# A change to a kernel

A Trainium2 kernel in raw Bass. Each change is traced through the code before it is run; then its result is given, and at the end why.

## The inputs

From the reference program:

~~~python
kernel_name = 'mk_macaron_d1_jaxref_r4_9d5a06'
~~~

The reference program's inputs, by name, type and shape:

~~~text
L0_attn_x: float32 [4, 1024, 256]
L0_attn_lnq_s: float32 [256]
L0_attn_lnq_b: float32 [256]
L0_attn_Wq: float32 [256, 1024]
L0_attn_bq: float32 [1024]
L0_attn_lnk_s: float32 [256]
L0_attn_lnk_b: float32 [256]
L0_attn_Wk: float32 [256, 1024]
L0_attn_bk: float32 [1024]
L0_attn_lnv_s: float32 [256]
L0_attn_lnv_b: float32 [256]
L0_attn_Wv: float32 [256, 1024]
L0_attn_bv: float32 [1024]
L0_attn_Wo: float32 [1024, 256]
L0_attn_bo: float32 [256]
L0_attn_lnm_s: float32 [256]
L0_attn_lnm_b: float32 [256]
L0_attn_W1: float32 [256, 512]
L0_attn_b1: float32 [512]
L0_attn_W2: float32 [512, 256]
L0_attn_b2: float32 [256]
L0_ffn_gate_W: float32 [256, 8]
L0_ffn_W1: float32 [8, 256, 128]
L0_ffn_b1: float32 [8, 128]
L0_ffn_W2: float32 [8, 128, 256]
L0_ffn_b2: float32 [8, 256]
L0_ffn_Ws1: float32 [256, 128]
L0_ffn_bs1: float32 [128]
L0_ffn_Ws2: float32 [128, 256]
L0_ffn_bs2: float32 [256]
L0_ffn_route_scale: float32 []
~~~

## The kernel

This version passes the check below. Parts that the changes do not touch are left out, as marked.

~~~python
from contextlib import ExitStack
import numpy as np
import concourse.bass as bass
from concourse import mybir
F32 = mybir.dt.float32
F32R = mybir.dt.float32r
U32 = mybir.dt.uint32
ALU = mybir.AluOpType
ACT = mybir.ActivationFunctionType
AX = mybir.AxisListType
P = 128
B, S, D = 4, 1024, 256
TOK = B * S
H, HD = 16, 64
AHD = H * HD
E, HID = 8, 128
NE = E + 1
MH = 2 * D
DC = D // P
BT = 512
# ... lines 21 to 29 left out
class Room:
    def __init__(self, start, kb):
        self.at, self.end = SBUF_AT + start * 1024 // 32 * 32, SBUF_AT + (start + kb) * 1024
    def skip(self, kb):
        self.at += kb * 1024
    def take(self, shape):
# ... lines 36 to 38 left out
        at = self.at
        self.at = at + (n + 31) // 32 * 32
# ... lines 41 to 44 left out
        self.small = Room(0, 3)
# ... lines 46 to 48 left out
        self.first = Room(57, 48)
        self.wide = Room(105, 64)
        self.rows = Room(169, 16)
        self.tail = Room(185, 20)
        self.kept = Room(205, 2)
# ... lines 54 to 56 left out
        self.kept = {}
        self.ffn = self.att = self.mlp = None
WHOLE = []
class Bank:
    def __init__(self, nc, ctx, tag):
        self.nc, self.ctx, self.tag = nc, ctx, tag
    def sb(self, name, shape, dt=F32, room=None):
        if room is not None:
            return self.nc.alloc_sbuf_tensor_at(f"{self.tag}_{name}", shape, dt, offset=room.take(shape))
        return self.ctx.enter_context(self.nc.sbuf_tensor(f"{self.tag}_{name}", shape, dt))
    def ps(self, name, shape, bank=None):
        if bank is not None:
            self.nc.psum_base = bank
            t = self.nc.alloc_psum_tensor(f"{self.tag}_{name}", shape, F32)
            self.nc.psum_base = 0
            return t
        return self.ctx.enter_context(self.nc.psum_tensor(f"{self.tag}_{name}", shape, F32))
    def sem(self, name):
# ... lines 75 to 80 stand in the diff
    whole = WHOLE[-1]
    kept = whole.kept
    rooms = Rooms()
    m = Bank(nc, whole.ctx, tag)
    if tail:
        ident = m.sb("ident", [P, P], room=rooms.kept)
        b2s = m.sb("b2s", [P, D], F32R, room=rooms.kept)
        mhalf = m.sb("mhalf", [P, NT], room=rooms.kept)
        b1 = m.sb("b1", [P, NE], room=rooms.small)
        gwp = m.sb("gwp", [P, DC, 2, E], F32R, room=rooms.small)
        rsc = m.sb("rsc", [P, 1], room=rooms.small)
        iota = m.sb("iota", [P, E], room=rooms.small)
        ebase = m.sb("ebase", [P, NT * E], room=rooms.small)
        bias = m.sb("bias", [P, PAIRS, 3], room=rooms.small)
        w1_kept = nc.dram_tensor("w1_kept", (P, 2, DC * NE * HID), F32, kind="Internal").ap()
        w2_kept = nc.dram_tensor("w2_kept", (P, 2, NE * D), F32, kind="Internal").ap()
        sel_kept = nc.dram_tensor("sel_kept", (P, E * P), F32, kind="Internal").ap()
        kept.update(ident=ident, b2s=b2s, mhalf=mhalf, b1=b1, gwp=gwp, rsc=rsc, iota=iota, ebase=ebase, bias=bias,
                    w1=w1_kept, w2=w2_kept, sel=sel_kept, small=rooms.small.at, last=rooms.kept.at)
        sel_in = m.sb("sel_in", [P, E * P], room=rooms.loads)
        w1_in = m.sb("w1_in", [P, DC * NE * HID], room=rooms.loads)
        w2_in = m.sb("w2_in", [P, NE * D], room=rooms.loads)
        xin = m.sb("xin", [P, 2, NT, D], room=rooms.xin)
        w2p = m.sb("w2p", [P, 2, NE * D], F32R, room=rooms.second)
        gated = m.sb("gated", [P, 3, BT], room=rooms.second)
        w1p = m.sb("w1p", [P, 2, DC * NE * HID], F32R, room=rooms.first)
        xT = m.sb("xT", [P, 2, DC, 2, BT], F32R, room=rooms.first)
        sel = m.sb("sel", [P, E * P], F32R, room=rooms.first)
        xn = m.sb("xn", [P, NT, D], room=rooms.first)
        gpad = m.sb("gpad", [P, NT, P], room=rooms.first)
        gst = m.sb("gst", [P, 2, BT], F32R, room=rooms.first)
# ... lines 112 to 119 stand in the diff
        zn = m.sb("zn", [P, NT, D], room=rooms.tail)
        zT = m.sb("zT", [P, DC, 2, BT], F32R, room=rooms.tail)
# ... lines 122 to 128 stand in the diff
        zmv = m.sb("zmv", [P, NT, 2], room=rooms.small)
        zrs = m.sb("zrs", [P, NT], room=rooms.small)
        zshift = m.sb("zshift", [P, NT], room=rooms.small)
        HID_BANK, GBC_BANK, ACC_BANK, AUX_BANK = 0, 2, 4, 6
    else:
        rooms.small.at = kept["small"]
        rooms.tail.skip(4)
        rooms.first.skip(16)
        ident, b2s, mhalf, b1, gwp = (kept[x] for x in ("ident", "b2s", "mhalf", "b1", "gwp"))
        rsc, iota, ebase = (kept[x] for x in ("rsc", "iota", "ebase"))
        w1p = m.sb("w1p", [P, 2, DC * NE * HID], F32R, room=rooms.loads)
        w2p = m.sb("w2p", [P, 2, NE * D], F32R, room=rooms.wide)
        xres = m.sb("xres", [P, NT, D], room=rooms.wide)
        res = m.sb("res", [P, NT, D], room=rooms.wide)
        sel = m.sb("sel", [P, E * P], F32R, room=rooms.tail)
        gpad = m.sb("gpad", [P, NT, P], room=rooms.tail)
# ... lines 145 to 151 left out
        HID_BANK, GBC_BANK, ACC_BANK, AUX_BANK = 2, 0, 6, 4
# ... lines 153 to 156 left out
    nl = m.sb("nl", [P, NT, E], room=rooms.small)
# ... lines 158 to 161 left out
    wt = m.sb("wt", [P, NT, TOP], room=rooms.small)
    ws = m.sb("ws", [P, NT], room=rooms.small)
    ga = m.sb("ga", [P, NT, E], room=rooms.small)
    gb_ = m.sb("gb_", [P, NT, E], room=rooms.small)
    ghi = m.sb("ghi", [P, NT, E], F32R, room=rooms.small)
    hid = m.ps("hid", [P, 2, BT], HID_BANK)
    gbc = m.ps("gbc", [P, 2, BT], GBC_BANK)
    acc = m.ps("acc", [P, NT, D], ACC_BANK)
    aux = m.ps("aux", [P, 2, BT], AUX_BANK)
# ... lines 171 to 182 stand in the diff
        return (e - 1) % NE
    QKV_AT = {(True, 3): ((0, 0),), (True, 5): ((0, 1),), (True, 8): ((1, 0), (1, 1)),
              (False, 0): ((2, 0),), (False, 1): ((2, 1),)}
# ... lines 186 to 193 left out
    def on_sync(sp):
        def first_loads():
            sp.dma_start(xin[:, 0], rows_of(src, 0)).then_inc(s["x_in"], 16)
# ... lines 197 to 215 stand in the diff
            sp.wait_ge(s["w1_lo"], 1)
            sp.dma_start(kept["w1"], w1p[:].bitcast(F32)).then_inc(s["kept"], 16)
            sp.dma_start(kept["sel"], sel[:].bitcast(F32)).then_inc(s["kept"], 16)
            sp.wait_ge(s["w2_lo"], 1)
            sp.dma_start(kept["w2"], w2p[:].bitcast(F32)).then_inc(s["kept"], 16)
        def weights_back():
            sp.wait_ge(whole.ffn_sems["kept"], 48)
            sp.dma_start(w1p[:].bitcast(F32), kept["w1"]).then_inc(s["w1_back"], 16)
            sp.dma_start(sel[:].bitcast(F32), kept["sel"]).then_inc(s["w1_back"], 16)
        def second_back():
            sp.dma_start(w2p[:].bitcast(F32), kept["w2"]).then_inc(s["w2_back"], 16)
# ... lines 227 to 234 left out
        def store_zT(i, to):
            sp.wait_ge(s["zT_lo"], (i + 2) * DC)
            sp.dma_start(to, zT[:].bitcast(F32).rearrange("p c k t -> p (c k) t")).then_inc(s["zT_out"], 16)
        def zT_rows(i):
            return tail["zT"][bass.ds(i, 1)].rearrange("n p c k t -> p (n c k) t")
        def store_rows(i, to):
            sp.wait_ge(s["res"], i * 2 + 2)
            sp.dma_start(to, res[:]).then_inc(s["res_out"], 16)
        def store_z(i, to):
            sp.wait_ge(s["z"], i + 1)
            sp.dma_start(to, zz[:]).then_inc(s["z_out"], 16)
        def body(i, par):
# ... lines 247 to 250 left out
            if has(i, -1):
                to = rows_of(dst, fixed(i - 1))
# ... lines 253 to 267 left out
        def store_qkv(k):
            sp.wait_ge(s["qkv_lo"], (k + 1) * DC)
            sp.dma_start(tail["w_split"][k], qkv_s[:].bitcast(F32)).then_inc(s["qkv_out"], 16)
# ... lines 271 to 293 left out
        return dict(store_zT_ahead=lambda: store_zT(NB - 2, zT_rows(NB - 2)),
                    store_rows=lambda: store_rows(NB - 1, rows_of(dst, NB - 1)),
                    store_z=lambda: store_z(NB - 1, rows_of(tail["z"], NB - 1)),
                    store_zT=lambda: store_zT(NB - 1, zT_rows(NB - 1)))
    def on_scalar(act):
        def normalise(to, x, rstd, shift_, counted):
            for t in range(NT):
                o = act.activation(to[:, t], x[:, t], ACT.Identity, bias=shift_[:, t:t + 1], scale=rstd[:, t:t + 1])
            o.then_inc(counted, 1)
        def z_norm(i):
            act.wait_ge(s["z_rstd"], i * 2 + 1)
            act.wait_ge(s["z_out"], i * 16 + 16)
            normalise(zz, res, zrs, zshift, s["z"])
        def zn_norm(i):
            act.wait_ge(s["z_rstd"], i * 2 + 2)
# ... lines 309 to 318 stand in the diff
            for c in range(DC):
                act.wait_ge(s["xT_ps"], i * DC + c + 1)
                act.activation(xT[:, par, c, 0], aux[:, c], ACT.Identity).then_inc(s["xT_hi"], 1)
        def zt_hi(i, c, ps):
            act.wait_ge(s["zT_ps"], i * DC + c + 1)
            if c == 0:
                act.wait_ge(s["zT_out"], i * 16 + 16)
            act.activation(zT[:, c, 0], ps, ACT.Identity).then_inc(s["zT_hi"], 1)
        def hi(i, e, first):
            if e >= 3 or not first:
                act.wait_ge(s["out"], i * NE + e - 2)
            if shared(e):
                act.wait_ge(s["gelu"], i * NE + e + 1)
                from_ = act_out
            else:
                act.wait_ge(s["gated"], i * E + e)
                from_ = gated
            act.activation(hp[:, e % 3, 0], from_[:, e % 3], ACT.Identity).then_inc(s["h_hi"], 1)
        def body(i, par, first, last):
            for e in range(NE):
                act.wait_ge(s["hid"], i * NE + e + 1)
                if e >= 3 or not first:
                    act.wait_ge(s["h_lo"], i * NE + e - 2)
                act.activation(act_out[:, e % 3], hid[:, (par + e) % 2], ACT.Gelu,
                               bias=b1[:, weights_of(e):weights_of(e) + 1]).then_inc(s["gelu"], 1)
# ... lines 344 to 356 left out
                if tail and (first or last):
                    for k, c in QKV_AT.get((first, e), ()):
                        qkv_hi(k, c)
# ... lines 360 to 376 stand in the diff
        over_blocks(act, body)
        hi(NB - 1, E, False)
        return dict(z_norm=lambda: z_norm(NB - 1), zn_norm=lambda: zn_norm(NB - 1),
                    zt_hi=lambda c, ps: zt_hi(NB - 1, c, ps))
    def on_gpsimd(pool):
        def first_fills():
            pool.memset(b2_in[:], 0.0).then_inc(s["zeroed"], 1)
            pool.memset(mhalf[:], -0.5)
            pool.memset(ebase[:], E_NUM)
# ... lines 386 to 392 stand in the diff
            stand_alone(pool, turns)
            if minus_mean is not None:
                pool.tensor_scalar(minus_mean[:], stats[:, :, 0], -1.0, 0.0, ALU.mult, ALU.add)
            pool.tensor_scalar(rstd[:], stats[:, :, 1], EPS, None, ALU.add).then_inc(veps, 1)
# ... lines 397 to 400 left out
        def z_rstds(i, which):
            n = i * 2 + which + 1
            rstds(zmv, s["z_stats"], zrs, s["z_veps"], s["z_rs"], n, zshift)
            pool.wait_ge(s["z_rs"], n)
            pool.tensor_tensor(zshift[:], zshift[:], zrs[:], ALU.mult).then_inc(s["z_rstd"], 1)
        def expneg(i):
# ... lines 407 to 413 stand in the diff
                z_rstds(i - 1, 0)
            if not last:
# ... lines 416 to 426 stand in the diff
        return dict(z_rstds=lambda which: z_rstds(NB - 1, which))
    def on_vector(dve):
        def norm_stats(x, t6, out, bn, stats, nbn):
# ... lines 430 to 448 left out
        def xt_lo(i, par):
            for c in range(DC):
                dve.wait_ge(s["xT_hi"], i * DC + c + 1)
                dve.tensor_tensor(xT[:, par, c, 1], aux[:, c], xT[:, par, c, 0].bitcast(F32),
                                  ALU.subtract).then_inc(s["xT_lo"], 1)
        def neg_logits(i):
            ps = aux[:, 0, 0:NT * 2 * E].rearrange("p (t k e) -> p t k e", t=NT, k=2)
            dve.wait_ge(s["logits"], i + 1)
            dve.tensor_scalar(gl[:], ps[:, :, 1], -1.0, None, ALU.mult).then_inc(s["gate"], 1)
            dve.wait_ge(s["gate"], i * GC + 1)
            dve.scalar_tensor_tensor(out=nl[:], in0=ps[:, :, 0], scalar=-1.0, in1=gl[:],
                                     op0=ALU.mult, op1=ALU.add).then_inc(s["neg"], 1)
# ... lines 461 to 467 left out
        def choices(i):
            link = linker(i * GC + 1)
            dve.wait_ge(s["expneg"], i + 1)
# ... lines 471 to 481 left out
        def gates(i):
# ... lines 483 to 489 left out
            places = iota[:].unsqueeze(1).broadcast_to([P, NT, E])
            dve.tensor_tensor(ga[:], places, idf[:, :, 0:1].broadcast_to([P, NT, E]), ALU.is_equal)
            link(dve.tensor_tensor(gb_[:], places, idf[:, :, 1:2].broadcast_to([P, NT, E]), ALU.is_equal))
            dve.tensor_tensor(ga[:], ga[:], wt[:, :, 0:1].broadcast_to([P, NT, E]), ALU.mult)
            link(dve.tensor_tensor(gb_[:], gb_[:], wt[:, :, 1:2].broadcast_to([P, NT, E]), ALU.mult))
            link(dve.tensor_tensor(ga[:], ga[:], gb_[:], ALU.add))
            dve.tensor_copy(ghi[:], ga[:]).then_inc(s["gate"], 1)
# ... lines 497 to 503 stand in the diff
            dve.tensor_copy(gst[:, par], aux[:, 0]).then_inc(s["gst"], 1)
        def gating(i, e):
            dve.wait_ge(s["gelu"], i * NE + e + 1)
            dve.wait_ge(s["gbc"], i * E + e)
            dve.tensor_tensor(gated[:, e % 3], gbc[:, (e - 1) % 2], act_out[:, e % 3],
                              ALU.mult).then_inc(s["gated"], 1)
        def lo(i, e):
            dve.wait_ge(s["h_hi"], i * NE + e + 1)
            from_ = act_out if shared(e) else gated
            dve.tensor_tensor(hp[:, e % 3, 1], from_[:, e % 3], hp[:, e % 3, 0].bitcast(F32),
                              ALU.subtract).then_inc(s["h_lo"], 1)
        def result(i):
            dve.wait_ge(s["out"], i * NE + NE)
            dve.wait_ge(s["xres"], i * 16 + 16)
            dve.wait_ge(s["res_out"], i * 16 + 16)
            for h in range(2):
                t = slice(2 * h, 2 * h + 2)
                dve.scalar_tensor_tensor(out=res[:, t], in0=acc[:, t], scalar=0.5,
                                         in1=xres[:, t], op0=ALU.mult, op1=ALU.add).then_inc(s["res"], 1)
        def z_stats(i):
            dve.wait_ge(s["res"], i * 2 + 2)
            norm_stats(res, zst6, zmv, s["z_bn"], s["z_stats"], i * 2 + 1)
        def zz_stats(i):
            dve.wait_ge(s["z"], i + 1)
            norm_stats(zz, zst6, zmv, s["z_bn"], s["z_stats"], i * 2 + 2)
        def qkv_lo(k, c):
            dve.wait_ge(s["qkv_hi"], k * DC + c + 1)
            dve.scalar_tensor_tensor(out=qkv_s[:, c, 1], in0=qkv_in[:, k, c], scalar=ln[:, k, c, 0:1],
                                     in1=qkv_s[:, c, 0].bitcast(F32), op0=ALU.mult, op1=ALU.subtract)\
                .then_inc(s["qkv_lo"], 1)
# ... lines 534 to 546 stand in the diff
            x_stats(0, 0)
            x_norm(0, 0, True)
            dve.wait_ge(s["gw_hi"], 1)
            dve.tensor_tensor(gwp[:, :, 1, :], gw_in[:].rearrange("p (c e) -> p c e", c=DC),
                              gwp[:, :, 0, :].bitcast(F32), ALU.subtract).then_inc(s["gw_lo"], 1)
            xt_lo(0, 0)
# ... lines 553 to 569 stand in the diff
                choices(0)
                gates(0)
            whole.mlp["vector"](dve, dict(x_stats=lambda: x_stats(0, 0), x_norm=lambda: x_norm(0, 0, True),
                                          xt_lo=lambda: xt_lo(0, 0), neg_logits=lambda: neg_logits(0), gates=gates_ahead))
        def body(i, par, first, last):
            for e in range(NE):
# ... lines 576 to 578 left out
                    result(i - 1)
                if e > 0:
                    lo(i, e - 1)
                elif not first:
# ... lines 583 to 588 stand in the diff
                    if e == 1:
                        x_norm(i + 1, 1 - par, False)
                    if e == 2:
# ... lines 592 to 594 left out
                if tail and not first:
                    if e == 3:
                        z_stats(i - 1)
# ... lines 598 to 601 left out
                        choices(i + 1)
                    if e == 8:
                        gates(i + 1)
# ... lines 605 to 614 stand in the diff
                    for k, c in QKV_AT.get((first, e), ()):
                        qkv_lo(k, c)
        over_blocks(dve, body)
# ... lines 618 to 623 stand in the diff
            pe.wait_ge(ready, i + 1)
            for c in range(DC):
                for t in range(NT):
                    o = pe.transpose(aux[:, c, t * P:(t + 1) * P], from_[:, t, c * P:(c + 1) * P], ident[:])
# ... lines 628 to 640 left out
        def gates_up(i):
            pe.wait_ge(s["gpad"], i + 1)
# ... lines 643 to 646 left out
        def first_layer(i, e, par, first):
            if e >= 2 or not first:
                pe.wait_ge(s["gelu"], i * NE + e - 1)
            n = 0
            x = weights_of(e)
            for c in range(DC):
                for a, b in PARTS:
                    o = pe.matmul(hid[:, (par + e) % 2], w1p[:, a, (c * NE + x) * HID:(c * NE + x + 1) * HID],
                                  xT[:, par, c, b], start=(n == 0), stop=(n == 5))
                    n += 1
            o.then_inc(s["hid"], 1)
        def gate(i, e, par, first):
            if shared(e):
# ... lines 660 to 665 stand in the diff
                pe.wait_ge(s["gated"], i * E + e - 2)
            pe.matmul(gbc[:, (e - 1) % 2], sel[:, (e - 1) * P:e * P], gst[:, par],
                      start=True, stop=True).then_inc(s["gbc"], 1)
        def second_layer(i, e, par, first):
            if e == 0:
                if first and tail:
                    pe.wait_ge(s["w2_lo"], 1)
                    pe.wait_ge(s["b2_stack"], 1)
# ... lines 674 to 676 left out
                for t in range(NT):
                    if not first and t % 2 == 0:
                        pe.wait_ge(s["res"], i * 2 - 1 + t // 2)
                    pe.matmul(acc[:, t], gst[:, par, t * P:(t + 1) * P], b2s[:],
                              start=(t % 2 == 0), stop=False, skip_group_check=True)
            pe.wait_ge(s["h_lo"], i * NE + e + 1)
            x = weights_of(e)
            for t in range(NT):
                for a, b in PARTS:
                    o = pe.matmul(acc[:, t], hp[:, e % 3, a, t * P:(t + 1) * P],
# ... lines 687 to 696 stand in the diff
                    second_layer(i, e - 2, par, first)
                elif not first:
                    second_layer(i - 1, E - 1 + e, 1 - par, False)
                if e == 0 and not first:
                    if tail:
                        pe.wait_ge(s["zT_lo"], (i - 1) * DC + 1)
# ... lines 703 to 708 left out
                if e == 8 and tail and not first:
                    if not last:
                        pe.wait_ge(s["neg"], i + 2)
                    transposes(i - 1, zn, s["zn"], s["zT_ps"])
        if tail:
            pe.wait_ge(s["gate_in"], 64)
# ... lines 715 to 728 stand in the diff
            pe.wait_ge(s["w1_back"], 32)
        over_blocks(pe, body)
        second_layer(NB - 1, E - 1, 1, False)
        second_layer(NB - 1, E, 1, False)
        def zT_up(c, ps):
            if c == 0:
                pe.wait_ge(s["zn"], NB)
# ... lines 736 to 742 stand in the diff
        return
    with WHOLE.pop().ctx as ctx:
        block = ctx.enter_context(nc.Block())
        @block.sync
        def _(sp):
            on_sync(sp)
        @block.scalar
        def _(act):
            on_scalar(act)
        @block.gpsimd
        def _(pool):
            on_gpsimd(pool)
        @block.vector
        def _(dve):
            on_vector(dve)
        @block.tensor
        def _(pe):
            on_tensor(pe)
def attention_phase(nc, turns, tag, w, zT, w_split, bias, att):
    PAIRS = AHD // P
# ... lines 763 to 770 left out
    kept = whole.kept
    f = whole.ffn_sems
    m = Bank(nc, whole.ctx, tag)
    rooms = Rooms()
    rooms.kept.at = kept["last"]
# ... lines 776 to 782 left out
    staged = m.sb("staged", [P, 2, BT], room=rooms.xin)
# ... lines 784 to 792 left out
    ov = m.ps("ov", [P, BT], 1)
    tr = m.ps("tr", [P, 2, BT], 2)
    sc = m.ps("sc", [P, 2, S], 4)
    kept.update(last=rooms.kept.at, pj=pj)
# ... lines 797 to 854 left out
    def on_sync(sp, ahead):
        rest = whole.ffn["sync"](sp)
# ... lines 857 to 880 left out
        def store(it, slot, pairs):
            b, hp = pair_of(it, slot)
            to = att[bass.ds(fixed(hp), 1), :, bass.ds(fixed(b * S), S)].rearrange("g p t -> p (g t)")
# ... lines 884 to 936 left out
        sp.wait_ge(s["att_out"], 16 * B * PAIRS)
# ... lines 938 to 942 left out
        sp.wait_ge(f["z_out"], NB * 16 + 16)
# ... lines 944 to 955 left out
    def on_scalar(act, ahead):
        rest = whole.ffn["scalar"](act)
# ... lines 958 to 960 left out
        def stage(kind, n, slot, g, start):
# ... lines 962 to 968 left out
            else:
                stand_alone(act, turns)
                o = act.activation(staged[:, slot], bank_of(n, start)[:], ACT.Identity,
                                   bias=bias_of(slice(0, P), g, "QK".index(kind)))
            o.then_inc(s["staged"], 1)
        for n, (kind, part) in enumerate(FIRST):
            stage(kind, n, n % 2, 0, True)
        def body(it, first, last):
            for k in steps(last):
                tile = it * ITER + k - LAG
                v = finished_at(k, first)
                if v:
                    vslot, vhead, blk, _ = v
                    r = rows_of_head(vhead)
                    n = it * BLOCKS + blk
# ... lines 984 to 989 stand in the diff
                    g = (2 * it + blk // 4) % PAIRS
                    act.activation(ao[r, vslot, blk % 2], ov[r], ACT.Identity,
                                   bias=bias_of(r, g, 2))\
# ... lines 993 to 1000 left out
                if not last:
# ... lines 1002 to 1005 left out
                    if piece_at(it, k):
                        kind, _, n, slot = piece_at(it, k)
# ... lines 1008 to 1017 left out
    def on_gpsimd(pool, ahead):
        rest = whole.ffn["gpsimd"](pool)
        def v_parts(slot, t):
            to = (v_s[:, 0] if slot == 0 else v_b[:])[:, 2 * t:2 * t + 2]
            return to[:, :, 0::3], to[:, :, 1:3]
        def values_hi(part, n, slot, nv):
            from_ = staged[:, slot].rearrange("p (t s h f) -> p t s h f", t=2, s=2, h=2)
            pool.wait_ge(s["staged"], n + 1)
# ... lines 1026 to 1029 left out
        def values_lo(part, n, slot, nv):
            from_ = staged[:, slot].rearrange("p (t s h f) -> p t s h f", t=2, s=2, h=2)
# ... lines 1032 to 1037 left out
        def heads_hi(kind, part, n, slot, pair_slot, nqk):
            (x0, x1), hi, _ = parts_of(kind, part, slot, pair_slot)
            pool.wait_ge(s["staged"], n + 1)
            stand_alone(pool, turns)
            pool.tensor_scalar(hi[0], x0, 1.0, 1.0, ALU.mult, ALU.mult).then_inc(s["head0_hi"], 1)
            pool.tensor_scalar(hi[1], x1, 1.0, 1.0, ALU.mult, ALU.mult).then_inc(s["head1_hi"], 1)
            pool.wait_ge(s["head1_hi"], nqk + 1)
        def heads_lo(kind, part, n, slot, pair_slot):
            (x0, x1), hi, lo = parts_of(kind, part, slot, pair_slot)
            pool.tensor_tensor(lo[0], x0, hi[0].bitcast(F32), ALU.subtract)
            pool.tensor_tensor(lo[1], x1, hi[1].bitcast(F32), ALU.subtract).then_inc(s["split"], 1)
            pool.wait_ge(s["split"], n + 1)
        for n, (kind, part) in enumerate(FIRST):
# ... lines 1051 to 1058 left out
        def normalise(u, k):
            pool.wait_ge(s["rden"], u + 1)
            stand_alone(pool, turns)
            pool.tensor_scalar(pr[:, k % NP], pr[:, k % NP], rden[:, k % NP:k % NP + 1], 1.0,
                               ALU.mult, ALU.mult).then_inc(s["normed"], 1)
# ... lines 1064 to 1072 left out
        def body(it, first, last):
            for k in steps(last):
# ... lines 1075 to 1077 left out
                if v and v[2] % 4 == 3:
                    pool.wait_ge(s["ov_read"], it * BLOCKS + v[2] + 1)
                    pool.wait_ge(s["half"], it * BLOCKS + v[2] + 1)
                    pool.tensor_tensor(ao[:, v[0]], ao[:, v[0]], half[:], ALU.add).then_inc(s["att"], 1)
# ... lines 1082 to 1095 left out
    def on_vector(dve, ahead):
        rest = whole.ffn["vector"](dve)
        for n, (kind, part) in enumerate(FIRST):
# ... lines 1099 to 1106 left out
        def body(it, first, last):
            for k in steps(last):
                u = it * ITER + k
                v = finished_at(k, first)
                if v:
                    _, vhead, blk, _ = v
# ... lines 1113 to 1119 left out
                if not last:
                    dve.wait_ge(s["sc"], u + 1)
                    if k % QT == 0:
                        dve.tensor_scalar(sc[0:1, k % 2, S - 1:S], sc[0:1, k % 2, S - 1:S], MASK, None,
                                          ALU.add).then_inc(s["masked"], 1)
# ... lines 1125 to 1131 left out
                if transposes_at(k, first, last):
                    t = (k - LAG) % ITER
                    for part in range(2):
                        dve.wait_ge(s["tr_hi"], 2 * (u - LAG) + part + 1)
                        to = pT[:, (t // 4) % 2, :, 4 * part:4 * part + 4, (t % 4) * P:(t % 4 + 1) * P]
                        dve.tensor_tensor(to[:, 1], tr[:, part].rearrange("p (t q) -> p t q", t=4),
                                          to[:, 0].bitcast(F32), ALU.subtract).then_inc(s["tr_lo"], 1)
                if ends(it) and k == STEPS + 6:
                    ahead["b1"]()
                if last and 2 < k < 5:
# ... lines 1142 to 1147 stand in the diff
    def on_tensor(pe, ahead):
        rest = whole.ffn["tensor"](pe)
        PARTS = ((0, 0), (0, 1), (1, 0))
        def project(kind, part, n, start):
            bank = bank_of(n, start)
            if not start:
                pe.wait_ge(s["staged"], n)
            elif n >= 2:
                pe.wait_ge(s["staged"], n - 1)
# ... lines 1157 to 1176 left out
        for n, (kind, part) in enumerate(FIRST):
# ... lines 1178 to 1180 left out
        def body(it, first, last):
            for k in steps(last):
# ... lines 1183 to 1215 left out
                if v and not (last and v[2] >= 0):
                    vslot, vhead, blk, q = v
                    if q == 0:
                        pe.wait_ge(s["tr_lo"], 2 * (u - LAG))
                        if blk == 0 and first:
                            pe.wait_ge(s["split"], before(it, 4))
                            pe.wait_ge(f["zT_lo"], (NB + 1) * DC)
                        elif blk == 0:
                            pe.wait_ge(s["split"], before(it, 0))
                        if blk == 4:
                            pe.wait_ge(s["v_in"], it * 16 + 16)
# ... lines 1227 to 1236 left out
                if not last and piece_at(it, k):
                    kind, part, n, _ = piece_at(it, k)
                    if kind == "K" and part == 0:
                        pe.wait_ge(s["wqk_in"], it * 64 + (k // STEPS) * 32 + 64)
                        if k >= STEPS:
                            pe.wait_ge(s["z_in"], it * 32 + 64)
                    if kind == "V" and part == 0:
                        pe.wait_ge(s["wv_in"], it * 16 + 32)
# ... lines 1245 to 1251 stand in the diff
        over_iterations(pe, body)
    whole.att = dict(sync=on_sync, scalar=on_scalar, gpsimd=on_gpsimd, vector=on_vector, tensor=on_tensor)
    whole.att_sems = s
def mlp_phase(nc, turns, tag, w, att, z, x1, x2):
    PAIRS = AHD // P
    HP = PAIRS // 2
    HC = MH // P
    PARTS = ((0, 0), (0, 1), (1, 0))
    whole = WHOLE[-1]
    kept = whole.kept
    f, a = whole.ffn_sems, whole.att_sems
    m = Bank(nc, whole.ctx, tag)
    rooms = Rooms()
    rooms.kept.at = kept["last"]
    ident, mhalf = kept["ident"], kept["mhalf"]
    ln = m.sb("ln", [P, DC, 2], room=rooms.kept)
    b1_in = m.sb("b1_in", [P, HC], room=rooms.kept)
    b1 = m.sb("b1", [P, HC], room=rooms.kept)
# ... lines 1270 to 1273 left out
    w1_in = m.sb("w1_in", [P, DC, MH], room=rooms.loads)
    w2_in = m.sb("w2_in", [P, HC, D], room=rooms.loads)
    rooms.loads.skip(2)
    bo = m.sb("bo", [P, D], room=rooms.loads)
    b2 = m.sb("b2", [P, D], room=rooms.loads)
    w1 = m.sb("w1", [P, 2, DC, MH], F32R, room=rooms.first)
# ... lines 1280 to 1294 left out
    w2 = m.sb("w2", [P, 2, HC, D], F32R, room=rooms.second)
# ... lines 1296 to 1315 left out
    def on_sync(sp, ahead):
# ... lines 1317 to 1320 left out
        def load_att(token, half):
            from_ = att[half * HP:(half + 1) * HP, :, bass.ds(token, BT)].rearrange("g p t -> p g t")
            sp.dma_start(att_in[half][:], from_).then_inc(s["att_in%d" % half], 16)
# ... lines 1324 to 1350 left out
        def body(i, par):
# ... lines 1352 to 1357 left out
            if has(i, -1):
                to = rows_of(x2, fixed(i - 1))
# ... lines 1360 to 1378 left out
    def on_scalar(act, ahead):
# ... lines 1380 to 1387 left out
        def gelu(i, hc):
            act.wait_ge(s["hid"], i * HC + hc + 1)
            act.activation(act_out[:, hc], hid[:, hc % 2], ACT.Gelu_apprx_tanh,
                           bias=b1[:, hc:hc + 1]).then_inc(s["gelu"], 1)
# ... lines 1392 to 1486 left out
    def on_vector(dve, ahead):
# ... lines 1488 to 1496 left out
        def first_bias():
            dve.wait_ge(s["b1_ps"], 1)
            dve.tensor_tensor(b1[:], kept["pj"][:, 0:HC], b1_in[:], ALU.add).then_inc(s["b1"], 1)
# ... lines 1500 to 1555 left out
    def on_tensor(pe, ahead):
# ... lines 1557 to 1564 left out
        def first_bias(ps):
            pe.wait_ge(s["w_in"], 16 * NW)
            for hc in range(HC):
                for c in range(DC):
                    o = pe.matmul(ps[:, hc:hc + 1], w1_in[:, c, hc * P:(hc + 1) * P], ln[:, c, 1:2],
                                  start=(c == 0), stop=(c == DC - 1))
            o.then_inc(s["b1_ps"], 1)
# ... lines 1572 to 1623 left out
def kernel(**inputs):
# ... lines 1625 to 1639 left out
    w1 = _np.concatenate([i["L0_ffn_W1"], i["L0_ffn_Ws1"][None]]).transpose(1, 0, 2).reshape(D, NE * HID)
# ... lines 1641 to 1647 left out
    give("iota", _np.tile(_np.arange(E, dtype=_np.float32), (P, 1)))
    sel = _np.zeros((P, E, P), _np.float32)
    for e in range(E):
        sel[e, e] = sel[E + e, e] = 1.0
    give("sel", sel.reshape(P, E * P))
    rows = _np.zeros((P, 2), _np.float32)
# ... lines 1654 to 1669 left out
    bias = scratch("bias", (P, AHD // P, 3))
# ... lines 1671 to 1679 left out
~~~

## The check

Each version is built for the chip and then run in the instruction-level simulator with its race detector on. The run must end, and the outputs must be finite and agree with the reference within bounds. A version can fail by a data race, a semaphore race, a deadlock, NaN or inf, wrong values, a read of memory that it has not written, or a refusal by the build. The simulator fills memory that was never written with NaN and refuses most reads of bytes that still belong to an earlier tile.

## Change 1, to the kernel above

~~~diff
--- before.py
+++ after.py
@@ -75,6 +75,8 @@
         return self.ctx.enter_context(self.nc.semaphore(f"{self.tag}_{name}"))
 def ffn_phase(nc, turns, tag, src, dst, w, tail):
     PAIRS = AHD // P
+    LOW = 32
+    AT_ONCE = 2
     QS = float(D) ** -0.5
     if tail:
         WHOLE.append(Whole(nc))
@@ -112,8 +114,6 @@
         hp = m.sb("hp", [P, 3, 2, BT], F32R, room=rooms.wide)
         act_out = m.sb("act_out", [P, 3, BT], room=rooms.wide)
         b2_in = m.sb("b2_in", [P, D], room=rooms.wide)
-        b2hi = m.sb("b2hi", [P, D], F32R, room=rooms.wide)
-        b2lo = m.sb("b2lo", [P, D], F32R, room=rooms.wide)
         xres = m.sb("xres", [P, NT, D], room=rooms.rows)
         res = m.sb("res", [P, NT, D], room=rooms.tail)
         zz = m.sb("zz", [P, NT, D], room=rooms.tail)
@@ -122,7 +122,6 @@
         qkv_s = m.sb("qkv_s", [P, DC, 2, AHD], F32R, room=rooms.wide)
         qkv_in = m.sb("qkv_in", [P, 3, DC, AHD], room=rooms.wide)
         gw_in = m.sb("gw_in", [P, DC * E], room=rooms.small)
-        rows = m.sb("rows", [P, 2], room=rooms.small)
         ln = m.sb("ln", [P, 3, DC, 2], room=rooms.small)
         c_in = m.sb("c_in", [P, 3, PAIRS], room=rooms.small)
         zst6 = m.sb("zst6", [P, NT, 6], room=rooms.small)
@@ -171,12 +170,14 @@
     names = ("veps x_in xres bn stats rstd xn xT_ps xT_hi xT_lo logits neg expneg "
              "gate gpad gT_ps gst hid gelu gbc gated h_hi h_lo out res res_out padded")
     if tail:
-        names += " gate_in w1_in w2_in zeroed gw_hi w1_hi w2_hi gw_lo w1_lo w2_lo b2_split b2_stack kept"
-        names += " z_veps z_bn z_stats z_rs z_rstd z zn zT_ps zT_hi zT_lo zT_out z_out qkv_in qs qkv_hi qkv_lo qkv_out bias_ps bias"
+        names += " gate_in w1_in w2_in zeroed gw_hi w1_hi w2_hi sel gw_lo w1_lo w2_lo b2_hi b2_stack kept"
+        names += " z_veps z_bn z_stats z_rs z_rstd z zn zT_ps zT_hi zT_lo zT_out z_out qkv_in v_in summed qs qkv_hi qkv_lo qkv_out bias_ps bias"
     else:
         names += " w1_back w2_back"
     s = {n: m.sem(n) for n in names.split()}
     GC = 13
+    FIRST_BIAS = ((0, 0, AT_ONCE), (1, 0, AT_ONCE))
+    LATER_BIAS = ((0, AT_ONCE, PAIRS), (1, AT_ONCE, PAIRS), (2, 0, PAIRS))
     def shared(e):
         return e == 0
     def weights_of(e):
@@ -197,19 +198,18 @@
             for to, from_ in ((ident, w["ident"]), (gw_in, w["gw"]), (iota, w["iota"]),
                               (rsc, w["rscale"].partition_broadcast(P))):
                 sp.dma_start(to[:], from_).then_inc(s["gate_in"], 16)
-            for to, from_ in ((b1[:], w["b1"]), (w1_in[:], w["w1"]), (sel_in[:], w["sel"])):
+            for to, from_ in ((b1[:], w["b1"]), (w1_in[:], w["w1"])):
                 sp.dma_start(to, from_).then_inc(s["w1_in"], 16)
+            sp.wait_ge(s["zeroed"], 1)
+            for at, to in ((0, E), (E, 2 * E + 1), (LOW, LOW + NE)):
+                sp.dma_start(b2_in[at:to], w["b2"][0:to - at]).then_inc(s["w2_in"], 16)
+            sp.dma_start(sel_in[:], w["sel"]).then_inc(s["w2_in"], 16)
+            sp.dma_start(w2_in[:], w["w2"]).then_inc(s["w2_in"], 16)
             sp.dma_start(ln[:], w["ln_qkv"]).then_inc(s["qkv_in"], 16)
             sp.dma_start(c_in[:], w["c_qkv"]).then_inc(s["qkv_in"], 16)
-            for k in range(3):
+            for k in range(2):
                 sp.dma_start(qkv_in[:, k], w["w_qkv"][k]).then_inc(s["qkv_in"], 16)
-            sp.wait_ge(s["zeroed"], 1)
-            for k in range(3):
-                sp.dma_start(b2_in[k * E:(k + 1) * E], w["b2"][0:E]).then_inc(s["w2_in"], 16)
-            for k in range(2):
-                sp.dma_start(b2_in[3 * E + k:3 * E + k + 1], w["b2"][E:NE]).then_inc(s["w2_in"], 16)
-            sp.dma_start(rows[:], w["rows"]).then_inc(s["w2_in"], 16)
-            sp.dma_start(w2_in[:], w["w2"]).then_inc(s["w2_in"], 16)
+            sp.dma_start(qkv_in[:, 2], w["w_qkv"][2]).then_inc(s["v_in"], 16)
             sp.wait_ge(s["xn"], 1)
             sp.dma_start(xin[:, 1], rows_of(src, 1)).then_inc(s["x_in"], 16)
         def keep_weights():
@@ -309,10 +309,12 @@
             normalise(zn, zz, zrs, zshift, s["zn"])
         def qkv_hi(k, c):
             if k == 0 and c == 0:
-                act.wait_ge(s["qkv_in"], 80)
+                act.wait_ge(s["qkv_in"], 64)
                 act.wait_ge(s["qs"], 1)
             if k > 0 and c == 0:
                 act.wait_ge(s["qkv_out"], k * 16)
+            if k == 2 and c == 0:
+                act.wait_ge(s["v_in"], 16)
             act.activation(qkv_s[:, c, 0], qkv_in[:, k, c], ACT.Identity, scale=ln[:, k, c, 0:1])\
                 .then_inc(s["qkv_hi"], 1)
         def xt_hi(i, par):
@@ -360,17 +362,20 @@
         if tail:
             act.sem_inc(s["z_out"], 16)
             act.sem_inc(s["zT_out"], 16)
-            act.preload_act_table(ACT.Gelu)
+            act.preload_act_table(ACT.Exp)
             act.wait_ge(s["gate_in"], 64)
             act.activation(gwp[:, :, 0, :], gw_in[:].rearrange("p (c e) -> p c e", c=DC), ACT.Identity)\
                 .then_inc(s["gw_hi"], 1)
+            act.wait_ge(s["w1_in"], 32)
+            act.activation(w1p[:, 0], w1_in[:], ACT.Identity).then_inc(s["w1_hi"], 1)
             xt_hi(0, 0)
-            act.wait_ge(s["w1_in"], 48)
-            act.activation(w1p[:, 0], w1_in[:], ACT.Identity)
-            act.activation(sel[:], sel_in[:], ACT.Identity).then_inc(s["w1_hi"], 1)
-            act.wait_ge(s["w2_in"], 112)
-            act.activation(b2hi[:], b2_in[:], ACT.Identity)
+            act.wait_ge(s["w2_in"], 80)
             act.activation(w2p[:, 0], w2_in[:], ACT.Identity).then_inc(s["w2_hi"], 1)
+            act.activation(b2s[:], b2_in[:], ACT.Identity).then_inc(s["b2_hi"], 1)
+            act.activation(sel[:], sel_in[:], ACT.Identity).then_inc(s["sel"], 1)
+            act.wait_ge(s["neg"], 1)
+            act.activation(nl[:], nl[:], ACT.Exp).then_inc(s["expneg"], 1)
+            act.preload_act_table(ACT.Gelu)
         else:
             whole.mlp["scalar"](act, dict(xt_hi=lambda: xt_hi(0, 0)))
             act.preload_act_table(ACT.Gelu)
@@ -386,7 +391,7 @@
         def pad():
             pool.memset(gpad[:], 0.0).then_inc(s["padded"], 1)
             pool.wait_ge(s["padded"], 1)
-            pool.memset(gpad[:, :, 3 * E:3 * E + 2], 1.0).then_inc(s["padded"], 1)
+            pool.memset(gpad[:, :, 2 * E:LOW + E + 1:LOW - E], 1.0).then_inc(s["padded"], 1)
             pool.wait_ge(s["padded"], 2)
         def rstds(stats, ready, rstd, veps, powed, n, minus_mean=None):
             pool.wait_ge(ready, n)
@@ -407,7 +412,17 @@
             pool.wait_ge(s["neg"], i + 1)
             pool.tensor_tensor(nl[:].rearrange("p t e -> p (t e)"), ebase[:],
                                nl[:].rearrange("p t e -> p (t e)"), ALU.pow).then_inc(s["expneg"], 1)
+        def bias_products(k):
+            pool.wait_ge(s["qkv_lo"], (k + 1) * DC)
+            for c in range(DC):
+                o = pool.tensor_scalar(qkv_in[:, k, c], qkv_in[:, k, c], ln[:, k, c, 1:2], 1.0, ALU.mult, ALU.mult)
+            o.then_inc(s["summed"], 1)
+            pool.wait_ge(s["summed"], 2 * k + 1)
+            pool.tensor_tensor(qkv_in[:, k, 0], qkv_in[:, k, 0], qkv_in[:, k, 1], ALU.add).then_inc(s["summed"], 1)
         def body(i, par, first, last):
+            if tail and last:
+                bias_products(0)
+                bias_products(1)
             if not last:
                 x_rstd(i + 1)
             if tail and not first:
@@ -416,11 +431,15 @@
                 expneg(i + 1)
             if tail and not first:
                 z_rstds(i - 1, 1)
+            if tail and last:
+                bias_products(2)
+                pool.wait_ge(s["summed"], 6)
         if tail:
             first_fills()
             pad()
             x_rstd(0)
-            expneg(0)
+            pool.wait_ge(s["w2_hi"], 1)
+            pool.tensor_tensor(w2p[:, 1], w2_in[:], w2p[:, 0].bitcast(F32), ALU.subtract).then_inc(s["w2_lo"], 1)
         else:
             whole.mlp["gpsimd"](pool, dict(pad=pad, x_rstd=lambda: x_rstd(0), expneg=lambda: expneg(0)))
         over_blocks(pool, body)
@@ -497,7 +516,7 @@
             dve.wait_ge(s["gate"], (i + 1) * GC)
             g = ghi[:].bitcast(F32)
             dve.tensor_copy(gpad[:, :, 0:E], g)
-            dve.tensor_copy(gpad[:, :, 2 * E:3 * E], g)
+            dve.tensor_copy(gpad[:, :, LOW:LOW + E], g)
             dve.tensor_tensor(gpad[:, :, E:2 * E], ga[:], g, ALU.subtract).then_inc(s["gpad"], 1)
         def gate_stack(i, par):
             dve.wait_ge(s["gT_ps"], i + 1)
@@ -534,13 +553,16 @@
         def zt_lo(i, c, ps):
             dve.wait_ge(s["zT_hi"], i * DC + c + 1)
             dve.tensor_tensor(zT[:, c, 1], ps, zT[:, c, 0].bitcast(F32), ALU.subtract).then_inc(s["zT_lo"], 1)
-        def qkv_bias():
-            dve.wait_ge(s["bias_ps"], 1)
-            for k in range(3):
-                o = dve.tensor_tensor(bias[:, :, k], gbc[:, 1, k * PAIRS:(k + 1) * PAIRS], c_in[:, k], ALU.add)
+        def qkv_bias(ps, n, which):
+            dve.wait_ge(s["bias_ps"], n)
+            at = 0
+            for k, a, b in which:
+                o = dve.tensor_tensor(bias[:, a:b, k], ps[:, at:at + b - a], c_in[:, k, a:b], ALU.add)
+                at += b - a
             o.then_inc(s["bias"], 1)
-            dve.wait_ge(s["bias"], 1)
-            dve.tensor_scalar(bias[:, :, 0], bias[:, :, 0], QS, None, ALU.mult).then_inc(s["bias"], 1)
+            dve.wait_ge(s["bias"], 2 * n - 1)
+            _, a, b = which[0]
+            dve.tensor_scalar(bias[:, a:b, 0], bias[:, a:b, 0], QS, None, ALU.mult).then_inc(s["bias"], 1)
         dve.sem_inc(s["res_out"], 16)
         if tail:
             dve.sem_inc(s["zT_lo"], DC)
@@ -553,17 +575,12 @@
             dve.wait_ge(s["w1_hi"], 1)
             dve.tensor_tensor(w1p[:, 1], w1_in[:], w1p[:, 0].bitcast(F32), ALU.subtract).then_inc(s["w1_lo"], 1)
             neg_logits(0)
-            dve.wait_ge(s["w2_hi"], 1)
-            dve.tensor_tensor(w2p[:, 1], w2_in[:], w2p[:, 0].bitcast(F32), ALU.subtract).then_inc(s["w2_lo"], 1)
-            dve.tensor_tensor(b2lo[:], b2_in[:], b2hi[:].bitcast(F32), ALU.subtract).then_inc(s["b2_split"], 1)
-            dve.wait_ge(s["b2_split"], 1)
-            dve.tensor_scalar(b2_in[:], b2lo[:].bitcast(F32), rows[:, 1:2], None, ALU.mult).then_inc(s["b2_split"], 1)
-            dve.wait_ge(s["b2_split"], 2)
-            dve.scalar_tensor_tensor(out=b2s[:], in0=b2hi[:].bitcast(F32), scalar=rows[:, 0:1], in1=b2_in[:],
-                                     op0=ALU.mult, op1=ALU.add).then_inc(s["b2_stack"], 1)
             dve.wait_ge(s["padded"], 2)
             choices(0)
             gates(0)
+            dve.wait_ge(s["b2_hi"], 1)
+            low = slice(LOW, 2 * LOW)
+            dve.tensor_tensor(b2s[low], b2_in[low], b2s[low].bitcast(F32), ALU.subtract).then_inc(s["b2_stack"], 1)
         else:
             def gates_ahead():
                 dve.wait_ge(s["padded"], 2)
@@ -583,6 +600,8 @@
                     lo(i - 1, NE - 1)
                 if e == 0:
                     gate_stack(i, par)
+                if tail and first and e == 0:
+                    qkv_bias(gbc[:, 1], 1, FIRST_BIAS)
                 if not last:
                     if e == 0:
                         x_stats(i + 1, 1 - par)
@@ -605,10 +624,8 @@
                 if tail and not first and e == 8:
                     for c in range(DC):
                         zt_lo(i - 1, c, aux[:, c])
-                if tail and first and e == 0:
-                    qkv_bias()
                 if tail and first and e == 2:
-                    dve.wait_ge(s["qkv_in"], 80)
+                    dve.wait_ge(s["qkv_in"], 64)
                     dve.tensor_scalar(ln[:, 0, :, 0], ln[:, 0, :, 0], QS, None, ALU.mult).then_inc(s["qs"], 1)
                     dve.wait_ge(s["qs"], 1)
                 if tail and (first or last):
@@ -618,6 +635,7 @@
         lo(NB - 1, E)
         result(NB - 1)
         return dict(z_stats=lambda: z_stats(NB - 1), zz_stats=lambda: zz_stats(NB - 1),
+                    bias=lambda ps: qkv_bias(ps, 2, LATER_BIAS),
                     zt_lo=lambda c, ps: zt_lo(NB - 1, c, ps))
     def on_tensor(pe):
         def transposes(i, from_, ready, done):
@@ -660,6 +678,8 @@
                 return
             if e == 1:
                 pe.wait_ge(s["gst"], i + 1)
+                if tail and first:
+                    pe.wait_ge(s["sel"], 1)
             if tail and first and e == 2:
                 pe.wait_ge(s["bias"], 2)
             if e >= 3 or not first:
@@ -687,10 +707,33 @@
                                   w2p[:, b, x * D:(x + 1) * D], start=False, stop=(e == NE - 1 and (a, b) == (1, 0)),
                                   skip_group_check=True)
             o.then_inc(s["out"], 1)
+        def first_bias():
+            pe.wait_ge(s["qkv_in"], 64)
+            at = 0
+            for k, a, b in FIRST_BIAS:
+                for g in range(a, b):
+                    for c in range(DC):
+                        o = pe.matmul(gbc[:, 1, at:at + 1], qkv_in[:, k, c, g * P:(g + 1) * P], ln[:, k, c, 1:2],
+                                      start=(c == 0), stop=(c == DC - 1))
+                    at += 1
+            o.then_inc(s["bias_ps"], 1)
+        def later_bias(part, parts, ps):
+            if part == 0:
+                pe.wait_ge(s["summed"], 6)
+            ones = iota[:, 1:2]
+            groups = [(k, g) for k, a, b in LATER_BIAS for g in range(a, b)]
+            n = len(groups) // parts
+            for at in range(part * n, part * n + n):
+                k, g = groups[at]
+                o = pe.matmul(ps[:, at:at + 1], qkv_in[:, k, 0, g * P:(g + 1) * P], ones, start=True, stop=True)
+            if part == parts - 1:
+                o.then_inc(s["bias_ps"], 1)
         def body(i, par, first, last):
             for e in range(NE):
                 first_layer(i, e, par, first)
                 if first and e == 1:
+                    if tail:
+                        first_bias()
                     gates_up(i)
                 gate(i, e, par, first)
                 if e >= 2:
@@ -715,14 +758,6 @@
             transposes(0, xn, s["xn"], s["xT_ps"])
             pe.wait_ge(s["gw_lo"], 1)
             logits(0, 0)
-            pe.wait_ge(s["qkv_in"], 80)
-            for k in range(3):
-                for g in range(PAIRS):
-                    for c in range(DC):
-                        o = pe.matmul(gbc[:, 1, k * PAIRS + g:k * PAIRS + g + 1],
-                                      qkv_in[:, k, c, g * P:(g + 1) * P], ln[:, k, c, 1:2],
-                                      start=(c == 0), stop=(c == DC - 1))
-            o.then_inc(s["bias_ps"], 1)
             pe.wait_ge(s["w1_lo"], 1)
         else:
             whole.mlp["tensor"](pe, dict(transposes=lambda: transposes(0, xn, s["xn"], s["xT_ps"]), logits=lambda: logits(0, 0)))
@@ -736,7 +771,7 @@
             for t in range(NT):
                 o = pe.transpose(ps[:, t * P:(t + 1) * P], zn[:, t, c * P:(c + 1) * P], ident[:])
             o.then_inc(s["zT_ps"], 1)
-        return dict(zT_up=zT_up)
+        return dict(zT_up=zT_up, bias=later_bias)
     if tail:
         whole.ffn = dict(sync=on_sync, scalar=on_scalar, gpsimd=on_gpsimd, vector=on_vector, tensor=on_tensor)
         whole.ffn_sems = s
@@ -984,6 +1019,7 @@
                     act.wait_ge(s["pv"], n + 1)
                     if blk == 0 and first:
                         act.wait_ge(f["z_out"], NB * 16 + 16)
+                        act.wait_ge(f["bias"], 4)
                     if blk % 4 == 0 and not first:
                         act.wait_ge(s["att_out"], it * 32 + (blk // 4) * 16 - 16)
                     stand_alone(act, turns)
@@ -1142,6 +1178,8 @@
                     ahead["att_lo"](k - 3)
                 if first and k == 2:
                     rest["zz_stats"]()
+                if first and k == 4:
+                    rest["bias"](ov)
                 if first and k in (5, 6):
                     rest["zt_lo"](k - 5, ov[:])
         over_iterations(dve, body)
@@ -1245,7 +1283,13 @@
                     project(kind, part, n, False)
                 if ends(it) and k == STEPS + 4:
                     ahead["b1"](pj)
+                if first and k < 4:
+                    if k == 0:
+                        pe.wait_ge(s["staged"], 4)
+                    rest["bias"](k, 4, ov)
                 if first and k in (5, 6):
+                    if k == 5:
+                        pe.wait_ge(f["bias"], 4)
                     if k == 6:
                         pe.wait_ge(f["zT_lo"], NB * DC + 1)
                     rest["zT_up"](k - 5, ov[:])
~~~

### Trace

1. The diff, hunk by hunk.
 - `LOW = 32` and `AT_ONCE = 2` are added. `b2hi`, `b2lo` and `rows` go, so `qkv_s` and `qkv_in` move down 2 KiB in `wide`.
 - Semaphores: `sel`, `b2_hi`, `v_in`, `summed` are new and `b2_split` goes. `FIRST_BIAS` and `LATER_BIAS` are new.
 - Sync: loads are reordered and regrouped on `w1_in`, `w2_in`, `qkv_in`, `v_in`.
 - ScalarE: new preamble order, Exp on `nl`, a new `b2s` write with the `sel` write moved behind it, changed thresholds.
 - GpSimd: `pad` columns change, `bias_products` is new, and it takes the low part of `w2p`.
 - VectorE: the gate copy goes to columns 32..39, `b2s[32:64]` is subtracted in place, and `qkv_bias` is split.
 - TensorE: `first_bias` in `gbc[:, 1]`, `later_bias` in `ov`.
 - Attention: calls at k = 0..4 and waits on `f["bias"]`.

2. DMA counts. `w1_in` has two loads, 32, and ScalarE waits 32. `w2_in` has three `b2_in` pieces, `sel_in` and `w2_in`: 5·16 = 80, waited as 80. `qkv_in` has `ln`, `c_in` and two weights: 64, waited as 64 in all three places. `v_in` is 16, waited before `qkv_hi(2, 0)`. Each threshold is the full total, so partial completions cannot satisfy it.

3. Does the gate stack still compute the bias? `b2_in` rows are 0..7, 8..16 and 32..40, disjoint; the source slices have 8, 9 and 9 rows. The rest is zero from the memset, ordered by `sp.wait_ge(s["zeroed"], 1)`. `gpad[:, :, 16:41:24]` gives columns 16 and 40. Gate high parts lie in 0..7 and 32..39, low parts in 8..15. `b2s` rows 0..16 hold b2 high, and rows 32..63 become b2 low. The products are hi·hi, lo·hi, hi·lo, with both shared rows times 1. `sel` is nonzero only in rows 0..15, so columns 32..40 do not leak into the gates.

4. `b2s[low]` is read and written in place over partitions 32..63; all operands start in quadrant 1 and have equal shape. VectorE first waits `b2_hi` 1. TensorE waits `b2_stack` 1, which follows `b2_hi`. Ordered.

5. Preamble cycle? ScalarE does `gw_hi`, `w1_hi`, `xt_hi`, `w2_hi`, `b2_hi`, `sel`, then waits `neg` 1. VectorE does `gw_lo`, `xt_lo`, `w1_lo`, `neg_logits(0)`. That needs `logits` from TensorE, which needs `xT_lo` and `gw_lo`. None of these needs Exp. `choices(0)` waits `expneg` 1, sent by ScalarE. GpSimd runs `pad()` and `x_rstd(0)`, then waits `w2_hi` before its subtraction. No loop closes.

6. Is Exp equal to `pow(ebase, nl)`? `nl` holds negated logits and `ebase` is filled with `E_NUM`, by its name e. The Trainium skill's page on ScalarE activation LUTs gives exp errors of at most a few hundred ULP, small unless the top choices nearly tie. `expneg` goes to 1 on ScalarE. GpSimd makes it 2 only after `neg` 2, and VectorE's `neg_logits(1)` comes after `choices(0)` consumed 1. The two increments are ordered. The Exp set also holds the cheap filler functions, and Gelu is loaded afterwards.

7. Who protects `sel`? It was written before `w1_hi`; now it follows `b2_hi`. TensorE's first use has `pe.wait_ge(s["sel"], 1)` at e == 1. `keep_weights` still waits only `w1_lo` before `sp.dma_start(kept["sel"], sel...)`, and no line inside it covers `sel`. The call lies in lines left out. If it stands directly after `first_loads`, the store races with ScalarE's write. If it follows a body that waited on block 1's `xn`, VectorE ran `lo(0, 0)` earlier, whose `h_hi` is behind `sel` on ScalarE. The printed lines do not decide; this stays the largest open risk.

8. First bias. TensorE writes four columns of `gbc[:, 1]` at e == 1, before `gates_up(0)`. VectorE at e == 0 runs `gate_stack(0)`, waiting on `gates_up`, then `qkv_bias`. No cross-wait: TensorE reaches both without `gst`. `bias` reaches 1, then 2. At e == 2 TensorE waits `bias` 2 before writing `gbc[:, 1]`. At e == 1 the slot is (1 − 1) % 2 = 0, the other bank. Columns: k = 0 in 0..1, k = 1 in 2..3, as VectorE's `at` counts.

9. `bias_products`. For k = 0 and 1 GpSimd waits `qkv_lo` 2 and 4, both sent in block 0 (e = 3, 5, 8). That covers ScalarE's and VectorE's reads of `qkv_in`. TensorE's read in `first_bias` precedes through `bias_ps`, which VectorE took before any `qkv_lo`. For k = 2 the wait of 6 comes at the end of the last body, while e = 0 and 1 there send 5 and 6. `summed` runs 1,2 / 3,4 / 5,6, with a wait on the odd value before each add. Both operands are in SBUF and each core stays in its own partitions.

10. Later bias. Groups are 6 + 6 + 8 = 20, and four parts give 5 each, exact. `iota[:, 1:2]` is 1.0, loaded under `gate_in` 64. Each group is one matmul with `start=True`, so clearing the bank's bits harms no open sum. VectorE at k = 4 waits `bias_ps` 2, then `bias` 3, and ends at 4. TensorE waits `f["bias"]` 4 at k == 5 before transposing into `ov`.

11. Is `ov` free at k == 0? TensorE waits `staged` 4 there. `project` alternates two banks in the start phase; whether `FIRST` has four items is left out. Four would fit two K and two Q parts. Body pieces wait `staged` n, a sign of one bank of their own.

12. Which biases does ScalarE need early? Pair 0 in `FIRST`, pair 1 in the first half; both come from `FIRST_BIAS`. The V bias has `act.wait_ge(f["bias"], 4)` at blk 0. Pair 2 should be staged from k >= STEPS, after it. VectorE's k = 4 step needs nothing from ScalarE's blk 0, so it does not deadlock.

13. Lifetimes. `qkv_in` ends at 105 KiB + 60416 B, inside the 65536 B room. It, `ln` and `c_in` are now read in attention up to k = 4. The attention buffer in `wide` is in left-out lines. Nothing printed shows an early overwrite.

14. GpSimd's `w2p[:, 1]` subtraction has its input ordered by `w2_hi`; TensorE and `keep_weights` both wait `w2_lo`. The removed VectorE version carried only that wait. Closed.

15. Weighing. No printed line yields a certain fault; counts, columns and cycles agree. The riskiest new access on printed lines is TensorE's late read of `qkv_in` through `ov`, closed by `pe.wait_ge(s["summed"], 6)` and the `staged` 4 wait. The remaining doubt is the store of `sel` in `keep_weights`, which would be a data race if called early, then an unseen overlay of `qkv_in`. The forecast is a pass with moderate confidence.

Verdict before the run: it passes the check (chance of passing: 64 in 100).

### Result

The version passed the check. It also gave the right result on a Trainium2 chip.

## Why change 1 passed

A near version failed with a data race:

~~~text
RaceCondition: Serialization hazard (Pool instruction with Q7 core 4 reading SBUF partitions 64-79 then Pool instruction with Q7 core 0 reading SBUF partitions 64-79): the earlier instruction is Pool instruction #99 and engine Pool is only synchronized with Pool instructions through #98 when the current instruction issues; two Q7 cores both reading, or both writing, the same 16 SBUF partitions at the same time can corrupt data and hang the Pool engine (seen on trn2 hardware). Make the Pool engine wait for the earlier instruction's completion before it issues the current one.
Earlier instruction:
[cut]
~~~

From that version to this one:

~~~diff
--- before.py
+++ after.py
@@ -434,4 +434,5 @@
             if tail and last:
                 bias_products(2)
+                pool.wait_ge(s["summed"], 6)
         if tail:
             first_fills()
@@ -720,9 +721,10 @@
             if part == 0:
                 pe.wait_ge(s["summed"], 6)
+            ones = iota[:, 1:2]
             groups = [(k, g) for k, a, b in LATER_BIAS for g in range(a, b)]
             n = len(groups) // parts
             for at in range(part * n, part * n + n):
                 k, g = groups[at]
-                o = pe.matmul(ps[:, at:at + 1], qkv_in[:, k, 0, g * P:(g + 1) * P], iota[:, 1:2], start=True, stop=True)
+                o = pe.matmul(ps[:, at:at + 1], qkv_in[:, k, 0, g * P:(g + 1) * P], ones, start=True, stop=True)
             if part == parts - 1:
                 o.then_inc(s["bias_ps"], 1)
~~~

The most fragile place is the end of `bias_products(2)`. Its last Pool instruction, `pool.tensor_tensor(qkv_in[:, k, 0], qkv_in[:, k, 0], qkv_in[:, k, 1], ALU.add)`, spans all 128 partitions, so core 4 reads partitions 64-79. The attention phase then issues Pool instructions on half heads. One that starts at partition 64 gives those same partitions to core 0.

The line `pool.wait_ge(s["summed"], 6)` after `bias_products(2)` makes Pool wait for that add, since the add raises `summed` to 6. The near version lacked it. Its message says Pool was synchronized only through #98 and that #99 had core 4 on partitions 64-79. Instruction #99 is likely this add. The later instruction is likely one of the half-head operations, such as `pool.tensor_scalar(hi[1], x1, 1.0, 1.0, ALU.mult, ALU.mult)`; the printed message is cut before naming the pair.

The rule comes from the message: two Q7 cores must not read, or write, the same 16 partitions at once. The GPSIMD page of the Trainium skill supports its premise: consecutive Pool instructions are no barrier between cores. TensorE's own wait on `summed` 6 does not hold Pool back before these half-head operations. Naming `iota[:, 1:2]` as `ones` changes nothing.

The trace in hindsight. The forecast was right, but no step reached the riskiest place. Step 9 checked the waits inside `bias_products` and noted "each core stays in its own partitions". That holds within the helper; the next Pool instructions and the trailing Pool wait were not examined. Step 15 named `pe.wait_ge(s["summed"], 6)` as the closing line, which does not hold Pool back.

Step 13 is false in one item: "`qkv_in` ... `ln` and `c_in` are now read in attention up to k = 4". The last reads of `ln` are in `bias_products`; attention reads `qkv_in` at k = 0..3 and `c_in` at k = 4. Its 60416 B recounts correctly.

Steps 7, 11, 12 and 13 rested partly on left-out lines. The pass settles, for the simulator, the doubts about the `sel` store, `ov` and overlays.

To carry over. When full-width Pool work is added ahead of Pool instructions that start at another partition, check that Pool itself waits for the last added instruction; another engine's wait on the same semaphore does not order Pool.
